# A change to a kernel

A Trainium2 kernel in raw Bass. Each change is traced through the code before it is run; then its result is given, and at the end why.

## The inputs

From the reference program:

~~~python
kernel_name = 'mk_seq_preln_d1_jaxref_r4_23bb2a'
~~~

The reference program's inputs, by name, type and shape:

~~~text
L0_attn_x: float32 [8, 512, 256]
L0_attn_Wq: float32 [256, 256]
L0_attn_bq: float32 [256]
L0_attn_Wk: float32 [256, 256]
L0_attn_bk: float32 [256]
L0_attn_Wv: float32 [256, 256]
L0_attn_bv: float32 [256]
L0_attn_Wo: float32 [256, 256]
L0_attn_bo: float32 [256]
L0_ffn_router_w: float32 [256, 8]
L0_ffn_router_b: float32 [8]
L0_ffn_w_c_fc: float32 [8, 256, 1024]
L0_ffn_b_c_fc: float32 [8, 1, 1024]
L0_ffn_w_gate: float32 [8, 256, 1024]
L0_ffn_b_gate: float32 [8, 1, 1024]
L0_ffn_w_c_proj: float32 [8, 1024, 256]
L0_ffn_b_c_proj: float32 [8, 1, 256]
~~~

## The kernel

This version passes the check below. Parts that the changes do not touch are left out, as marked.

~~~python
import concourse.bass as bass
from concourse import mybir
from contextlib import ExitStack
import numpy as np
F32 = mybir.dt.float32
F32R = mybir.dt.float32r
BF16 = mybir.dt.bfloat16
I32 = mybir.dt.int32
ALU = mybir.AluOpType
ACT = mybir.ActivationFunctionType
AXX = mybir.AxisListType.X
P = 128
BATCH, T, C = 8, 512, 256
TT = T // P
CK = C // P
HEADS, DH = 16, 16
GH = 4
NG = HEADS // GH
# ... lines 19 to 24 left out
E, K, HID = 8, 2, 1024
CAP = int(1.2 * K * T // E)
EROWS = BATCH * CAP
NSLOT = E * EROWS
# ... lines 29 to 43 left out
def wait(eng, sem, n):
    if isinstance(n, int) and n <= 0:
        return
    eng.wait_ge(sem, n)
# ... lines 48 to 51 left out
def there(b, first, last):
    return not isinstance(b, int) or first <= b <= last
# ... lines 54 to 58 left out
class Region:
    def __init__(self, nc, place):
        self.nc, (self.at, self.end) = nc, place
    def skip(self, size):
        self.at += size
    def take(self, name, shape, dt=F32):
        offset = self.at
        self.at += int(np.prod(shape[1:])) * (2 if dt == BF16 else 4)
        assert self.at <= self.end
        return self.nc.alloc_sbuf_tensor_at(name, shape, dt, offset=offset, align_bytes=4)[:]
# ... lines 69 to 73 left out
def attention_phase(nc, d, rt, block, outer):
    ctx = ExitStack()
    with ctx:
        def sb(name, shape, dt=F32):
            return ctx.enter_context(nc.sbuf_tensor(name, shape, dt))
        def sem(name):
            rt[name] = outer.enter_context(nc.semaphore(name))
            return rt[name]
        early, late, kept = (Region(nc, rt[name]) for name in ("early", "late", "kept"))
        rope_table = early.take("rope_table", [P, 2 * T])
        cos, sin = rope_table[:, COS:COS + T], rope_table[:, SIN:SIN + T]
        consts = kept.take("consts_sb", [P, NCONST - 2 * T])
# ... lines 86 to 91 left out
        tri_bf = kept.take("tri_bf", [P, P], BF16)
        ones_bf = kept.take("ones_bf", [P, P], BF16)
        zeros = early.take("zeros", [P, NSLOT * C // P // FILLS])
        wq = [early.take(f"wq_{part}", [P, CK, C], F32R) for part in ("hi", "lo")]
        wk = [early.take(f"wk_{part}", [P, CK, C], F32R) for part in ("hi", "lo")]
        wv = [early.take(f"wv_{part}", [P, CK, C], F32R) for part in ("hi", "lo")]
        wr = kept.take("wr", [P, CK, 32])
        bqk = sb("bqk", [P, 4])
        bv_all = sb("bv_all", [P, C])
        bo_all = kept.take("bo_all", [P, C])
        rb_all = kept.take("rb_all", [P, E])
        attn = late.take("attn", [P, TT, C])
        attnT = late.take("attnT", [P, CK, T])
        xr = late.take("xr", [P, TT, C])
        pv_sb = late.take("pv_sb", [P, T])
        wo = late.take("wo", [P, CK, C])
        hT = late.take("hT", [P, CK, T])
# ... lines 109 to 115 stand in the diff
        rs1 = sb("rs1", [P, 3, TT])
        xn = early.take("xn", [P, TT, C])
        xnT = [early.take(f"xnT_{part}", [P, CK, T], F32R) for part in ("hi", "lo")]
        qk_b = early.take("qk_b", [P, 2, T])
# ... lines 120 to 123 left out
        qst = sb("qst", [ROWS, NG, GH, T], F32R)
        kst = sb("kst", [ROWS, NG, GH, T], F32R)
# ... lines 126 to 128 left out
        rden = kept.take("rden", [P, TT, GH])
        stats2 = kept.take("stats2", [P, TT, 6])
        mv2 = kept.take("mv2", [P, TT, 2])
        rs2 = kept.take("rs2", [P, 3, TT])
        lgT = kept.take("lgT", [P, P])
        logits = kept.take("logits", [P, TT, E])
        top = kept.take("top", [P, 2, TT])
        picked = kept.take("picked", [P, 2, TT])
        eq = kept.take("eq", [P, TT, E])
        onehot = kept.take("onehot", [P, TT, K, E])
        onehot_bf = kept.take("onehot_bf", [P, TT, K, E], BF16)
        posm = kept.take("posm", [P, TT, K, E])
        pos = kept.take("pos", [P, TT, K])
# ... lines 142 to 148 stand in the diff
        pvb = ps[:, 6, :]
        misc = ps[:, 7, :]
        ld_const, ld_w = sem("ld_const"), sem("ld_w")
        ld_proj = [sem(f"ld_proj{i}") for i in range(3)]
        w_high = sem("w_high")
        ld_x, ld_xr, st_x1 = sem("ld_x"), sem("ld_xr"), sem("st_x1")
# ... lines 155 to 161 stand in the diff
        maxT_done, atT_done = sem("maxT_done"), sem("atT_done")
        xT_done, qk_done, v_done = sem("xT_done"), sem("qk_done"), sem("v_done")
        oT_done, o_done, hT_done = sem("oT_done"), sem("o_done"), sem("hT_done")
        lt_done, lg_done, pf_done = sem("lt_done"), sem("lg_done"), sem("pf_done")
# ... lines 166 to 171 left out
        mv1_done, mv2_done, xn_done, h_done = sem("mv1_done"), sem("mv2_done"), sem("xn_done"), sem("h_done")
# ... lines 173 to 176 left out
        dve_step, newton1, newton2 = sem("dve_step"), sem("newton1"), sem("newton2")
        hilo_half = sem("hilo_half")
        sp_passed, dve_passed, pool_passed = sem("sp_passed"), sem("dve_passed"), sem("pool_passed")
# ... lines 180 to 192 stand in the diff
        def bank_of(b, g, u):
            return ps[:, FIRST.index((g, u)), :] if isinstance(b, int) and b == -1 else misc
        def piece_there(b, g, kind):
            s = 4 * b + g
            return {
                "M": there(s, 1, 32) if isinstance(b, int) else True,
                "A": there(s, 3, 34) if isinstance(b, int) else True,
                "X": there(b, -1, 6), "Q": there(b, -1, 6), "V": there(b, -1, 6),
                "T": there(b, 1, 8), "O": there(b, 1, 8),
                "H": there(b, 2, 9), "L": there(b, 2, 9), "R": there(b, 2, 9), "F": there(b, 2, 9),
            }[kind]
        def freed(b, g, kind, n):
            return {
                "M": (negmax_out, 4 * b + g),
                "A": (at_out, 4 * b + g - 2),
                "X": (xl_out, 2 * b + 2 + n + 1),
                "Q": (qk_out, 4 * b + 4 + n + 1),
# ... lines 210 to 215 left out
                "F": (pf_out, b - 2 + 1),
            }[kind]
        def last_piece(b, g, u):
            if isinstance(b, int) and b == -1:
                return None
            keys = sorted(PIECES)
            at = keys.index((g, u))
            for back in range(1, 2 * len(keys)):
                k = at - back
                bb = b if k >= 0 else b - 1
                gg, uu = keys[k % len(keys)]
                kind, n = PIECES[gg, uu]
                if (not isinstance(bb, int) or bb >= -1) and piece_there(bb, gg, kind):
                    if isinstance(bb, int) and bb == -1 and kind not in "XQV":
                        continue
                    return freed(bb, gg, kind, n)
# ... lines 232 to 239 left out
        def in_pairs(bank):
            return ps[:, bank, :].rearrange("p (h k) -> p h k", h=2)
        def scores1(u, width):
# ... lines 243 to 248 stand in the diff
        @block.sync
        def _(sp):
            def load_x(b):
                wait(sp, xn_done, b)
                sp.dma_start(x_in[:], d["x"][bass.ts(b, T), :].rearrange("(t p) c -> p t c", p=P)).then_inc(ld_x, 16)
            def store_hilo(b, n):
                wait(sp, hilo_done, 4 * b + n + 1)
                dst = rt["qk"][b, n % 2, :, bass.ts(n // 2, P), :]
                sp.dma_start(dst.rearrange("h p t -> p h t"), hilo[:, n].bitcast(F32)).then_inc(st_hilo[n // 2], 16)
            def load_stack(b, g):
                wait_apart(sp, st_hilo[g // 2], 32 * (b + 1), sp_passed)
                wait_apart(sp, p2_done, TILES2 * (4 * b + g - 3), sp_passed)
                group = bass.ts(g, GH * DH)
# ... lines 262 to 275 left out
            def body_slot(b, g, u):
                if isinstance(b, int) and (b, g, u) in FIRST_LOAD_AT:
                    rt["load_first_weights"](sp, FIRST_LOAD_AT.index((b, g, u)))
                if u == 0 and g == 0 and there(b, 1, 6):
                    load_x(b + 1)
                if u == 0 and g < 3 and there(b, 1, 7):
# ... lines 282 to 288 stand in the diff
                    sp.dma_start(xr[:], d["x"][bass.ts(b - 1, T), :].rearrange("(t p) c -> p t c", p=P))\
                        .then_inc(ld_xr, 16)
                if (g, u) in ((1, 7), (2, 2), (2, 4), (3, 1)) and there(b, 0, 6):
                    store_hilo(b + 1, ((1, 7), (2, 2), (2, 4), (3, 1)).index((g, u)))
                if (g, u) == (3, 4) and there(b, 1, 8):
                    wait(sp, o_out, 2 * b)
                    sp.dma_start(rt["x1"][bass.ts(b - 1, T), :].rearrange("(t p) c -> p t c", p=P), x1[:])\
# ... lines 296 to 310 left out
            for g in range(1, NG):
# ... lines 312 to 320 left out
        def _(pe):
            mm = nc.tensor.matmul
            def free_banks(s, u, second):
                wait(pe, red_done, 8 * s + u - 1 if there(s, 0, 31) else 8 * 32)
# ... lines 325 to 335 left out
            def mask2(u):
                j = u // 2
                at = P * j - min(P * j, T - 2 * P)
# ... lines 339 to 379 left out
            def turn(dst, src_of, n):
                for k in range(n):
                    last = nc.tensor.transpose(dst[:, bass.ts(k, P)], src_of(k), ident)
                return last
            def piece(b, g, u):
# ... lines 385 to 387 left out
                s, misc = 4 * b + g, bank_of(b, g, u)
# ... lines 389 to 391 left out
                if kind == "M":
                    wait(pe, red_done, 8 * s)
                    nc.tensor.transpose(misc[0:TT * GH, 0:P], mx[:, (g - 1) % 2].rearrange("p h i -> p (h i)"), ident)\
                        .then_inc(maxT_done, 1)
                elif kind == "A":
                    wait(pe, pv_out, s - 2)
                    turn(misc, lambda k: pv_sb[:, bass.ts(k, P)], TT).then_inc(atT_done, 1)
                elif kind == "X":
                    wait(pe, xn_done, b + 2)
                    turn(misc, lambda k: xn[:, k, bass.ts(n, P)], TT).then_inc(xT_done, 1)
                elif kind == "Q":
                    wait(pe, xl_out, 2 * (b + 2))
                    product3(nc, misc, [([w[:, c, bass.ts(n // 2, P)] for w in (wq, wk)[n % 2]], [x[:, c, :] for x in xnT])
                                   for c in range(CK)]).then_inc(qk_done, 1)
                elif kind == "V":
                    for k in range(2):
                        last = product3(nc, misc[:, bass.ts(k, C)],
                                       [([x[:, c, bass.ts(2 * n + k, P)] for x in xnT], [w[:, c, :] for w in wv])
                                        for c in range(CK)])
                    last.then_inc(v_done, 1)
                elif kind == "T":
                    wait(pe, at_out, 4 * b)
                    turn(misc, lambda k: attn[:, k, bass.ts(n, P)], TT).then_inc(oT_done, 1)
                elif kind == "O":
                    wait(pe, oT_out, 2 * b)
                    for k in range(2):
                        for c in range(CK):
                            last = mm(misc[:, bass.ts(k, C)], attnT[:, c, bass.ts(2 * n + k, P)], wo[:, c, :],
                                      start=(c == 0), stop=(c == CK - 1))
# ... lines 421 to 427 stand in the diff
                        for k in range(TT):
                            last = mm(misc[32 * k:32 * k + 32, 0:P], wr[:, c, :], hT[:, c, bass.ts(k, P)],
                                      start=(c == 0), stop=(c == CK - 1))
                    last.then_inc(lt_done, 1)
                elif kind == "R":
                    wait(pe, lt_out, b - 1)
                    turn(misc, lambda k: lgT[:], 1).then_inc(lg_done, 1)
                elif kind == "F":
                    wait(pe, oh_done, b - 1)
                    out = misc[:, 0:TT * K * E].rearrange("p (t k e) -> p t k e", t=TT, k=K)
                    flat = misc[:, 0:TT * K * E]
                    mm(flat, tri_bf[:], onehot_bf[:].rearrange("p t k e -> p (t k e)"), start=True, stop=False)
                    for j in range(TT - 1):
                        mm(out[:, j + 1:TT].rearrange("p t k e -> p t (k e)"), ones_bf[:],
                           onehot_bf[:, j].rearrange("p k e -> p (k e)")
                           .rearrange("p (a n) -> p a n", a=1).to_broadcast([P, TT - 1 - j, K * E]),
# ... lines 444 to 448 left out
            def body(b):
                for g in range(4):
                    s = 4 * b + g
                    for u in range(SLOTS):
                        if (g, u) not in before_late(b):
                            continue
                        first, second = there(b, 0, 7), not isinstance(b, int) or 0 <= s - 2 <= 31
# ... lines 456 to 473 left out
            for g, u in FIRST:
                if PIECES[g, u][0] != "X":
                    pe.wait_ge(w_split, {("Q", 0): 1, ("Q", 1): 2, ("Q", 2): 1, ("Q", 3): 2}.get(PIECES[g, u], 3))
# ... lines 477 to 489 left out
        def _(act):
            A = nc.scalar.activation
            def exps(t, u):
                j, pr = u // 2, u % 2
                q0 = min(P * j, T - 2 * P)
                if u >= PAIRED:
# ... lines 496 to 498 left out
                    A(probs[:, j % 2, 2 * pr:2 * pr + 2, P * j:T],
# ... lines 500 to 502 left out
                for hh in range(2):
# ... lines 504 to 506 left out
                    A(probs[:, j % 2, 2 * pr + hh, P * j:T], ps[:, banks2(u)[hh], P * j - q0:T - q0], ACT.Exp,
                      scale=float(DH) ** -0.5).then_inc(exp_done, 1)
            def max_out(b, g):
                s = 4 * b + g
                wait(act, maxT_done, s)
                wait(act, p2_done, TILES2 * (s - 3) + 1)
# ... lines 513 to 519 stand in the diff
                    wait(act, atT_done, s - 3)
                    A(pv_sb[:], pvb, ACT.Copy).then_inc(pv_out, 1)
                if (g, u) in ((0, 7), (1, 0)) and piece_there(b, g, "X"):
                    n = g
                    wait(act, xT_done, 2 * b + 2 + n + 1)
                    wait(act, v_done, 2 * (b + 1))
                    A(xnT[0][:, n, :], bank_of(b, 0, 6 + n), ACT.Copy).then_inc(xT_out, 1)
                if (g, u - 1) in Q_AT and piece_there(b, g, "Q"):
                    n = Q_AT.index((g, u - 1))
# ... lines 529 to 532 left out
                    A(qk_b[:, n % 2, :], bank_of(b, g, u - 1), ACT.Identity, bias=bqk[:, part:part + 1])\
                        .then_inc(qk_out, 1)
                if (g, u) in ((2, 6), (2, 7)) and piece_there(b, g, "T"):
# ... lines 536 to 538 left out
                    A(attnT[:, n, :], misc, ACT.Copy).then_inc(oT_out, 1)
                if (g, u) in ((0, 2), (0, 3)) and there(b, 2, 9):
                    n = u - 2
                    wait(act, hT_done, 2 * (b - 2) + n + 1)
                    A(hT[:, n, :], misc, ACT.Copy).then_inc(hT_out, 1)
                if (g, u) == (0, 5) and there(b, 2, 9):
                    wait(act, lt_done, b - 1)
                    A(lgT[:], misc[:, 0:P], ACT.Copy).then_inc(lt_out, 1)
                if (g, u) == (1, 4) and there(b, 2, 9):
                    wait(act, dlt_done, b - 1)
                    A(ex[:], dlt[:], ACT.Exp).then_inc(ex_done, 1)
# ... lines 550 to 554 left out
            for n in range(CK):
                act.dma_start(bqk[:, n:n + 1], d["bq"][bass.ts(n, P)].rearrange("(p a) -> p a", a=1)).then_inc(ld_w, 16)
# ... lines 557 to 564 left out
            for i, (raw_w, w) in enumerate(((raw_q, wq), (raw_k, wk), (raw_v, wv))):
                act.wait_ge(ld_proj[i], 16)
                A(w[0], raw_w, ACT.Copy).then_inc(w_high, 1)
# ... lines 568 to 570 left out
            def first_hi(n):
                act.wait_ge(rope_done, n + 1)
                A(hilo[:, n, 0, :], rope_s[:, n % 2, :], ACT.Copy).then_inc(hilo_half, 1)
# ... lines 574 to 586 left out
        def _(dve):
# ... lines 588 to 607 left out
            def normalise(dst, src, mv, rs, done):
                for k in range(TT):
                    ins = V.tensor_scalar(dst[:, k, :], src[:, k, :], mv[:, k, 0:1], rs[:, 1, k:k + 1],
                                          ALU.subtract, ALU.mult)
                ins.then_inc(done, 1)
# ... lines 613 to 619 left out
            def route(chain, b, part):
                if part == 0:
                    wait(dve, lg_done, b - 1)
                    V.tensor_tensor(logits[:], misc[:, 0:P].rearrange("p (t r) -> p t r", t=TT)[:, :, 0:E],
                                    rb_all[:].unsqueeze(1).to_broadcast([P, TT, E]), ALU.add).then_inc(lg_out, 1)
# ... lines 625 to 629 left out
                chain(V.scalar_tensor_tensor(logits[:], onehot[:, :, 0, :], -3e38, logits[:], ALU.mult, ALU.add))
# ... lines 631 to 633 left out
            def probabilities(chain, b):
                wait(dve, ex_done, b - 1)
                pr = rt["prob"][:, bass.ts(b - 2, TT * K)].rearrange("p (t k) -> p t k", k=K)
                chain(V.tensor_scalar(dlt[:], ex[:], 1.0, None, ALU.add))
# ... lines 638 to 640 left out
            def slots(chain, b, part):
                if part == 0:
                    wait(dve, pf_done, b - 1)
                    V.tensor_tensor(posm[:], misc[:, 0:TT * K * E].rearrange("p (t k e) -> p t k e", t=TT, k=K),
                                    onehot[:], ALU.mult).then_inc(pf_out, 1)
                    return
                dve.wait_ge(pf_out, b - 1)
                chain(V.reduce_sum(pos[:], posm[:], AXX))
                chain(V.tensor_scalar(over[:], pos[:], float(CAP - 1), float(NSLOT), ALU.is_gt, ALU.mult))
                chain(V.tensor_scalar(pos[:], pos[:], float(CAP - 1), base[:, 0:1], ALU.min, ALU.add))
# ... lines 651 to 657 stand in the diff
                s = 4 * b + g
                if u == 4 and piece_there(b, g, "A"):
                    at = misc.rearrange("p (t h r) -> p t h r", t=TT, h=GH)
                    wait(dve, atT_done, s - 2)
                    chain(V.reciprocal(rden[:], at[:, :, :, DH]))
# ... lines 663 to 665 left out
                    V.tensor_tensor(attn[:, :, g3 * GH * DH:(g3 + 1) * GH * DH].rearrange("p t (h r) -> p t h r", h=GH),
                                    at[:, :, :, 0:DH], rden[:].unsqueeze(3).to_broadcast([P, TT, GH, DH]),
                                    ALU.mult).then_inc(at_out, 1)
                if (g, u) in ((0, 7), (1, 0)) and there(b, -1, 6):
# ... lines 670 to 674 left out
                if (g, u - 1) in V_AT and there(b, -1, 6):
                    n = V_AT.index((g, u - 1))
                    wait(dve, v_done, 2 * b + 2 + n + 1)
                    wait(dve, pv_done, 16 * b)
                    V.tensor_tensor(v_sb[:, (b + 1) % 2, 2 * n:2 * n + 2, :, 0:DH],
                                    bank_of(b, g, u - 1).rearrange("p (k h r) -> p k h r", k=2, h=HEADS),
                                    bv_all[:].rearrange("p (a h r) -> p a h r", a=1, h=HEADS).to_broadcast([P, 2, HEADS, DH]),
                                    ALU.add).then_inc(v_out, 1)
                if (g, u) in ((3, 2), (3, 3)) and piece_there(b, g, "O"):
# ... lines 684 to 687 left out
                    V.tensor_tensor(x1[:, 2 * n:2 * n + 2, :], misc.rearrange("p (k c) -> p k c", k=2),
                                    xr[:, 2 * n:2 * n + 2, :], ALU.add).then_inc(o_out, 1)
                if (g, u) == (1, 6) and there(b, 2, 9):
                    slots(chain, b, 0)
                if (g, u) in ((0, 6), (1, 1), (1, 2)) and there(b, 2, 9):
                    route(chain, b, ((0, 6), (1, 1), (1, 2)).index((g, u)))
                if there(b, 0, 7):
# ... lines 695 to 701 left out
                if (g, u) == (0, 0) and there(b, -1, 6):
                    wait(dve, ld_x, 16 * (b + 2))
                    layer_stats(chain, x_in, stats1, mv1, mv1_done)
                if (g, u) == (0, 5) and there(b, -1, 6):
                    wait(dve, rs1_done, b + 2)
                    wait(dve, xT_done, 2 * (b + 1))
# ... lines 708 to 714 stand in the diff
                    wait_apart(dve, qk_out, 4 * b + 4 + n + 1, dve_passed)
                    wait_apart(dve, hilo_done, 4 * b + 4 + n - 1, dve_passed)
                    chain(V.stream_shuffle(rope_s[:, n % 2, :], qk_b[:, n % 2, :], [i ^ GH for i in range(32)]))
                    V.tensor_tensor(rope_s[:, n % 2, :], rope_s[:, n % 2, :], sin, ALU.mult).then_inc(sin_done, 1)
                if (g, u) in ((1, 4), (1, 7), (2, 1), (2, 7)) and there(b, -1, 6):
                    n = ((1, 4), (1, 7), (2, 1), (2, 7)).index((g, u))
                    wait(dve, sin_done, 4 * b + 4 + n + 1)
                    wait(dve, cos_done, 4 * b + 4 + n + 1)
                    V.tensor_tensor(rope_s[:, n % 2, :], rope_c[:, n % 2, :], rope_s[:, n % 2, :], ALU.add)\
                        .then_inc(rope_done, 1)
                if (g, u) == (3, 3) and piece_there(b, g, "O"):
                    wait(dve, o_out, 2 * b)
# ... lines 727 to 735 stand in the diff
                    body_slot(chain, b, g, u)
                    if isinstance(b, int) and (b, g, u) in FIRST_SPLIT_AT:
                        rt["split_first_hi"](dve, FIRST_SPLIT_AT.index((b, g, u)))
                return chain if not there(b, -1, 7) else chain.k
# ... lines 740 to 785 left out
        def _(pool):
            G = nc.gpsimd
            def rsqrt(before, mv, rs, done, newton_step):
# ... lines 789 to 794 left out
                step(G.tensor_scalar(v, mv[:, :, 1], EPS, None, ALU.add))
                step(G.tensor_scalar(y.bitcast(I32), v.bitcast(I32), -0.5, RSQRT_MAGIC, ALU.mult, ALU.add))
                for it in range(3):
                    step(G.tensor_tensor(a, y, y, ALU.mult))
                    step(G.tensor_tensor(a, a, v, ALU.mult))
                    step(G.tensor_scalar(a, a, -0.5, 1.5, ALU.mult, ALU.add))
# ... lines 801 to 807 stand in the diff
                if (g, u) == (0, 1) and there(b, -1, 6):
                    wait(pool, mv1_done, b + 2)
                    wait_apart(pool, xn_done, b + 1, pool_passed)
                    rsqrt(b + 1, mv1, rs1, rs1_done, newton1)
                if (g, u) == (3, 4) and there(b, 1, 8):
                    wait(pool, mv2_done, b)
                    wait_apart(pool, h_done, b - 1, pool_passed)
                    rsqrt(b - 1, mv2, rs2, rs2_done, newton2)
                if (g, u - 1) in Q_AT and there(b, -1, 6):
                    n = Q_AT.index((g, u - 1))
                    wait(pool, qk_out, 4 * b + 4 + n + 1)
                    wait(pool, rope_done, 4 * b + 4 + n - 1)
                    G.tensor_tensor(rope_c[:, n % 2, :], qk_b[:, n % 2, :], cos, ALU.mult).then_inc(cos_done, 1)
                first = isinstance(b, int) and b == -1
                if (g, u) in ((1, 5), (2, 2)) and first:
                    n = ((1, 5), (2, 2)).index((g, u)) * 2
                    pool.wait_ge(hilo_half, n + 1)
                    wait(pool, hilo_done, n)
                    G.tensor_tensor(hilo[:, n, 1, :], rope_s[:, n % 2, :], hilo[:, n, 0, :].bitcast(F32),
                                    ALU.subtract).then_inc(hilo_done, 1)
                if (g, u) in ((1, 5), (2, 0), (2, 2), (2, 7)) and not first and there(b, 0, 6):
                    n = ((1, 5), (2, 0), (2, 2), (2, 7)).index((g, u))
                    wait(pool, rope_done, 4 * b + 4 + n + 1)
                    wait_apart(pool, st_hilo[n // 2], 32 * (b + 1), pool_passed)
                    G.tensor_scalar(hilo[:, n, 0, :], rope_s[:, n % 2, :], 1.0, 0.0, ALU.mult, ALU.add)\
                        .then_inc(hilo_half, 1)
                    pool.wait_ge(hilo_half, 4 * b + 4 + n + 1)
                    G.tensor_tensor(hilo[:, n, 1, :], rope_s[:, n % 2, :], hilo[:, n, 0, :].bitcast(F32),
                                    ALU.subtract).then_inc(hilo_done, 1)
                if (g, u) == (2, 1) and there(b, 1, 8):
# ... lines 838 to 852 stand in the diff
                pool.dma_start(flat[:, bass.ts(n, zeros.shape[1])], zeros[:]).then_inc(st_zero, 16)
            def body(b):
                for n, (g, u) in enumerate(before_late(b)):
                    body_slot(b, g, u)
                    if isinstance(b, int) and b < 2 and n % 5 == 3 and n < 30:
                        fill(6 * b + n // 5)
                    if isinstance(b, int) and (b, g, u) in FIRST_SPLIT_AT:
                        rt["split_first_lo"](pool, FIRST_SPLIT_AT.index((b, g, u)))
            pool.dma_start(kst[ZROW:ROWS].rearrange("r g h t -> r (g h t)"),
                          d["rows"][1:2].bitcast(F32R).to_broadcast([2, NG * GH * T])).then_inc(ld_ones, 16)
            pool.dma_start(qst[ZROW:MROW].rearrange("r g h t -> r (g h t)"), d["rows"][0:1].bitcast(F32R))\
                .then_inc(ld_ones, 16)
            G.memset(zeros[:], 0.0).then_inc(z_ready, 1)
# ... lines 866 to 869 left out
            pool.wait_ge(st_zero, 16 * FILLS)
# ... lines 871 to 875 left out
def channel_order(a):
    return a.reshape(*a.shape[:-1], NG, GH, DH).swapaxes(-1, -2).reshape(a.shape)
# ... lines 878 to 892 left out
def first_weights(nc, d, rt, outer):
    def sem(name):
        rt[name] = outer.enter_context(nc.semaphore(name))
        return rt[name]
# ... lines 897 to 905 left out
    def load_first_weights(sp, part):
        if part == 0:
            sp.wait_ge(rt["xn_done"], BATCH)
            sp.wait_ge(rt["v_done"], 2 * BATCH)
            sp.wait_ge(rt["v_out"], 2 * BATCH)
            sp.wait_ge(rt["st_zero"], 16 * FILLS)
            for c in range(CK):
                sp.wait_ge(rt[f"st_hilo{c}"], 32 * BATCH)
# ... lines 914 to 924 left out
    rt.update(load_weights=load_weights, load_first_weights=load_first_weights,
              split_first_hi=split_first_hi, split_first_lo=split_first_lo)
# ... lines 927 to 936 left out
def expert_phase(nc, d, rt, block):
    FULL = 3 * P
    BLK = ((0, FULL), (FULL, FULL), (2 * FULL, EROWS - 2 * FULL))
    WMAX = BLK[2][1]
    RING = 12
# ... lines 942 to 947 left out
    with ctx:
        def sb(name, shape, dt=F32):
            return ctx.enter_context(nc.sbuf_tensor(name, shape, dt))
        def sem(name):
            return ctx.enter_context(nc.semaphore(name))
# ... lines 953 to 980 left out
        NB = TT * K
# ... lines 982 to 992 left out
        got_low, got_high = ([sem(f"got_{kind}{b}") for b in range(BATCH)] for kind in ("low", "high"))
# ... lines 994 to 1025 left out
        def slots_at(name, e, off, size):
            return rt[name][bass.ds(e * EROWS + off, size), :]
# ... lines 1028 to 1031 left out
        def late_slots(engine, e, c):
            if isinstance(e, int) and e == 0:
                for at in LATE_SLOTS[engine].get(c, ()):
                    rt["late_slot"][engine](*at)
        @block.sync
        def _(sp):
            def load_rows(e, n, par):
                off, width = BLK[n]
                full = width // P
                sp.dma_start(rows[:, par, 0:full], slots_at("tok", e, off, full * P).rearrange("(k p) c -> p k c", p=P))\
                    .then_inc(ld_rows[par], 16)
                if width % P:
                    sp.dma_start(rows[0:width % P, par, full], slots_at("tok", e, off + full * P, width % P))\
                        .then_inc(ld_tail, 16)
            def load_bias(e, epar):
                sp.dma_start(b_proj[:, epar, :], d["bp"][e].to_broadcast([P, C])).then_inc(ld_bp[epar], 16)
            def store(e, n):
                for k, size in tiles(n):
                    q = TB[n] + k
                    wait(sp, tile_out, NTE * e + q + 1)
                    sp.dma_start(slots_at("o", e, BLK[n][0] + P * k, size), o_sb[0:size, q % OB, :]).then_inc(st_o[q % OB], 16)
            def body(half, par):
                e = 2 * half + par
                for n in range(3):
# ... lines 1056 to 1063 left out
                        rt["load_weights"](sp, e + 1, n, 1 - par)
                    e0, n0 = step_of(e, n - 1)
                    if real(e0):
                        store(e0, n0)
# ... lines 1068 to 1079 stand in the diff
            load_bias(0, 0)
            experts(sp, body)
            store(LAST, 2)
            for stored in st_o:
                sp.wait_ge(stored, 16 * NTE // OB * E)
            for stored in st_y:
                sp.wait_ge(stored, 16 * BATCH // len(y))
            sp.wait_ge(rt["st_x1"], 16 * BATCH)
        @block.tensor
        def _(pe):
            mm = nc.tensor.matmul
            def turn(e, half, epar, n, c):
                par = side(epar, n)
                if c == 0:
                    pe.wait_ge(ld_rows[par], 16 * nth_rows(half, epar, n) + 16)
                    if n == 2:
                        pe.wait_ge(ld_tail, 16 * e + 16)
                if not (isinstance(e, int) and 3 * e + n < 1):
                    pe.wait_ge(xl_done, 2 * (3 * e + n - 1) + c + 1)
                for k, size in tiles(n):
                    last = nc.tensor.transpose(ps[:, TURN + c, P * k:P * k + size], rows[0:size, par, k, bass.ts(c, P)],
                                               ident[0:size, 0:size])
                last.then_inc(turned, 1)
            def up(e, n, par, hc):
# ... lines 1104 to 1109 left out
                for kind, bank, free, done in ((0, FC, fc_out, fc_done), (1, GATE, gated_done, gate_done)):
# ... lines 1111 to 1113 left out
                    product3(nc, ps[:, bank + hc % 2, 0:width],
                            [([w_[:, c, bass.ts(hc, P)] for w_ in w], [x[:, sd, c, 0:width] for x in (xh, xl)])
                             for c in range(CK)]).then_inc(done, 1)
            def project(e, n, par):
                if n == 0:
                    pe.wait_ge(w_ready, 3 * e + 3)
                    if isinstance(e, int) and e == 0:
                        pe.wait_ge(rt["pv_out"], NG * BATCH)
                        pe.wait_ge(rt["pf_out"], BATCH)
# ... lines 1123 to 1164 left out
        def _(act):
            A = nc.scalar.activation
            def silu(e, n, hc):
# ... lines 1168 to 1175 left out
                A(hid[:, hc % 2, 0:width], gated[:, hc % 2, 0:width], ACT.Silu).then_inc(hid_done, 1)
            def batch_rows(name, b):
                return name[bass.ts(b, T), :].rearrange("(t p) c -> p t c", p=P)
            def load_y(b):
                if b == 0:
                    act.wait_ge(w_ready, 3 * E)
                    act.wait_ge(rt["st_x1"], 16 * BATCH)
                if b >= len(y):
                    act.wait_ge(st_y[b % len(y)], 16)
                act.dma_start(y[b % len(y)], batch_rows(rt["x1"], b)).then_inc(ld_y[b % len(y)], 16)
# ... lines 1186 to 1223 left out
        def _(dve):
# ... lines 1225 to 1236 left out
            def hid_lo(n, hc):
                u = 8 * (3 * LAST + n) + hc
                n, hc = (n, hc) if hc >= 0 else (n - 1, HK - 1)
                width, at = BLK[n][1], (8 * n + hc) % RING
# ... lines 1241 to 1244 left out
            def sort_entries():
# ... lines 1246 to 1252 left out
                V.tensor_scalar(in_turn[:, 0], in_turn[:, 1], -1.0, 1.0, ALU.mult, ALU.add).then_inc(sort_step, 1)
                dve.wait_ge(sort_step, 3)
                for k in range(2):
# ... lines 1256 to 1258 left out
                    V.tensor_tensor(share[:, k], share[:, k], part[:], ALU.add).then_inc(sort_step, 1)
# ... lines 1260 to 1273 left out
            def tiles_out(e, half, n, par):
                if n == 0:
                    dve.wait_ge(ld_bp[par], 16 * half + 16)
                for k, size in tiles(n):
# ... lines 1278 to 1283 left out
                    V.tensor_tensor(o_sb[0:size, q % OB, :], ps[0:size, PROJ + q % 2, 0:C], b_proj[0:size, par, :],
                                    ALU.add).then_inc(tile_out, 1)
            def body(half, par):
                e = 2 * half + par
                for n in range(3):
                    width = BLK[n][1]
                    for hc in range(HK):
# ... lines 1291 to 1295 left out
                        V.scalar_tensor_tensor(gated[:, hc % 2, 0:width], ps[:, GATE + hc % 2, 0:width],
                                               b_gate[:, e, hc:hc + 1], fc[:, hc % 2, 0:width],
                                               ALU.add, ALU.mult).then_inc(gated_done, 1)
# ... lines 1299 to 1321 left out
        def _(pool):
            G = nc.gpsimd
            def hid_lo(e, n, hc):
# ... lines 1325 to 1328 left out
                width, at = BLK[n][1], (8 * n + hc) % RING
                pool.wait_ge(ah_done, u + 1)
                G.tensor_tensor(al[:, at, 0:width], hid[:, hc % 2, 0:width], ah[:, at, 0:width].bitcast(F32),
                                ALU.subtract).then_inc(al_done, 1)
            def body(half, par):
# ... lines 1334 to 1337 left out
                for n in range(3):
                    for hc in range(HK):
# ... lines 1340 to 1342 left out
                        if ahead:
                            if isinstance(e, int) and e == 0:
                                if (n, hc) == (0, 0):
                                    pool.wait_ge(rt["pv_done"], 4 * NG * BATCH)
                                if (n, hc) == (1, 0):
                                    pool.wait_ge(rt["o_out"], 2 * BATCH)
# ... lines 1349 to 1356 stand in the diff
                                    pool.wait_ge(gate_done, 24 * e)
                                if n == 2 and not (isinstance(e, int) and e < 1):
                                    pool.wait_ge(proj_done, NTE * e)
                                if not isinstance(e, int):
                                    pool.sem_inc(pool_passed, 1)
                            G.tensor_scalar(w_hi[1 - par][n][:, cols], src, 1.0, 0.0, ALU.mult, ALU.add)\
                                .then_inc(w_split, 1)
                        hid_lo(e, n, hc - 1)
                        if ahead:
                            pool.wait_ge(w_split, 8 * (3 * e + n) + hc + 1)
                            ins = G.tensor_tensor(w_lo[1 - par][n][:, cols], src,
# ... lines 1368 to 1377 left out
            def gather(b, k):
# ... lines 1379 to 1386 left out
                for t in range(TT):
                    col = b * TT + t
                    G.indirect_dma_start(
                        out=buf[:, t, :], out_offset=None, in_=rt["o"][0:there_now],
                        in_offset=bass.IndirectOffsetOnAxis(ap=row_of[:, k, col:col + 1], axis=0),
                        bounds_check=there_now - 1, oob_is_err=False).then_inc((got_low, got_high)[k][b], 16)
# ... lines 1393 to 1401 left out
def build(nc, d):
    ctx = ExitStack()
    with ctx:
        def dram(name, shape):
            return nc.dram_tensor(name, shape, F32, kind="Internal").ap()
        rt = {
# ... lines 1408 to 1416 left out
            "ps": ctx.enter_context(nc.psum_tensor("ps", [P, 8, T], F32)),
# ... lines 1418 to 1453 left out
~~~

## The check

Each version is built for the chip and then run in the instruction-level simulator with its race detector on. The run must end, and the outputs must be finite and agree with the reference within bounds. A version can fail by a data race, a semaphore race, a deadlock, NaN or inf, wrong values, a read of memory that it has not written, or a refusal by the build. The simulator fills memory that was never written with NaN and refuses most reads of bytes that still belong to an earlier tile.

## Change 1, to the kernel above

~~~diff
--- before.py
+++ after.py
@@ -109,7 +109,7 @@
         x1 = late.take("x1", [P, TT, C])
         raw_q, raw_k = (late.take(f"raw_{side}", [P, CK, C]) for side in "qk")
         raw_v = Region(nc, (late.at, late.end)).take("raw_v", [P, CK, C])
-        hn = late.take("hn", [P, TT, C])
+        hn = Region(nc, (late.at - 4 * CK * C * 2, late.end)).take("hn", [P, 2, TT, C])
         x_in = early.take("x_in", [P, TT, C])
         stats1 = sb("stats1", [P, TT, 6])
         mv1 = sb("mv1", [P, TT, 2])
@@ -142,7 +142,7 @@
         over = kept.take("over", [P, TT, K])
         slot_f = kept.take("slot_f", [P, TT, K])
         base = kept.take("base", [P, 1])
-        put_at = kept.take("put_at", [P, TT * K], I32)
+        put_at = kept.take("put_at", [P, 2, TT * K], I32)
         dlt = kept.take("dlt", [P, TT])
         ex = kept.take("ex", [P, TT])
         ps = rt["ps"]
@@ -155,7 +155,8 @@
         st_hilo = [sem(f"st_hilo{c}") for c in range(CK)]
         ld_stack = [sem(f"ld_stack{g}") for g in range(NG)]
         ld_max = sem("ld_max")
-        st_zero, st_tok = sem("st_zero"), sem("st_tok")
+        st_zero = sem("st_zero")
+        st_tok = rt["st_tok"] = [sem(f"st_tok{i}") for i in range(2)]
         made, z_ready = sem("made"), sem("z_ready")
         ld_ones, wr_set = sem("ld_ones"), sem("wr_set")
         p1_done, p2_done, pv_done = sem("p1_done"), sem("p2_done"), sem("pv_done")
@@ -180,13 +181,14 @@
         PIECES = {
             (0, 0): ("M", 0), (0, 1): ("H", 0), (0, 2): ("H", 1), (0, 3): ("A", 0), (0, 4): ("L", 0), (0, 5): ("R", 0),
             (0, 6): ("X", 0), (0, 7): ("X", 1),
-            (1, 0): ("M", 0), (1, 1): ("Q", 0), (1, 3): ("A", 0), (1, 4): ("Q", 1), (1, 5): ("F", 0),
+            (1, 1): ("Q", 0), (1, 2): ("M", 0), (1, 3): ("A", 0), (1, 4): ("Q", 1), (1, 5): ("F", 0),
             (1, 6): ("Q", 2),
-            (2, 0): ("M", 0), (2, 1): ("Q", 3), (2, 3): ("A", 0), (2, 4): ("V", 0), (2, 5): ("T", 0),
+            (2, 1): ("Q", 3), (2, 2): ("M", 0), (2, 3): ("A", 0), (2, 4): ("V", 0), (2, 5): ("T", 0),
             (2, 6): ("T", 1),
             (3, 0): ("M", 0), (3, 1): ("O", 0), (3, 2): ("O", 1), (3, 3): ("A", 0),
             (3, 5): ("V", 1),
         }
+        M_AT = tuple(next(u for gg, u in PIECES if gg == g and PIECES[gg, u][0] == "M") for g in range(NG))
         V_AT = ((2, 4), (3, 5))
         Q_AT = ((1, 1), (1, 4), (1, 6), (2, 1))
         FIRST = [at for at in sorted(PIECES) if PIECES[at][0] in "XQV"]
@@ -243,6 +245,10 @@
             if u >= PAIRED:
                 return [ps[:, bank, 0:width] for bank in banks1(u)]
             return [in_pairs(banks1(u)[0])[:, hh, 0:width] for hh in range(2)]
+        def slots_at(b):
+            return (3, 1) if b < BATCH else (2, 1)
+        def scatters_at(b):
+            return ((3, 2), (3, 3), (3, 6), (3, 7)) if b < BATCH else ((2, 1), (2, 3), (2, 4), (2, 6))
         def before_late(b):
             return [(g, u) for g in range(NG) for u in range(SLOTS)
                     if not (isinstance(b, int) and b == BATCH) or (g, u) < LATE_FROM]
@@ -282,7 +288,7 @@
                     load_stack(b, g + 1)
                 if u == 0 and g == 3 and there(b, 0, 6):
                     load_stack(b + 1, 0)
-                if u == 1 and piece_there(b, g, "M"):
+                if u == M_AT[g] + 1 and piece_there(b, g, "M"):
                     send_max(b, g)
                 if (g, u) == (1, 4) and there(b, 1, 8):
                     wait(sp, o_out, 2 * (b - 1))
@@ -421,7 +427,7 @@
                     last.then_inc(o_done, 1)
                 elif kind == "H":
                     wait(pe, h_done, b - 1)
-                    turn(misc, lambda k: hn[:, k, bass.ts(n, P)], TT).then_inc(hT_done, 1)
+                    turn(misc, lambda k: hn[:, b % 2, k, bass.ts(n, P)], TT).then_inc(hT_done, 1)
                 elif kind == "L":
                     wait(pe, hT_out, 2 * (b - 1))
                     for c in range(CK):
@@ -513,7 +519,7 @@
                 A(negmax[:, (g - 1) % 2, :], misc[0:TT * GH, 0:P], ACT.Copy, scale=-1.0).then_inc(negmax_out, 1)
             def body_slot(b, g, u):
                 s = 4 * b + g
-                if u == 1 and piece_there(b, g, "M"):
+                if u == M_AT[g] + 1 and piece_there(b, g, "M"):
                     max_out(b, g)
                 if u == 2 and (not isinstance(b, int) or 0 <= s - 3 <= 31):
                     wait(act, pv_done, 4 * (s - 2))
@@ -651,7 +657,8 @@
                 chain(V.scalar_tensor_tensor(slot_f[:], picked[:].rearrange("p k t -> p t k"), -float(EROWS),
                                              pos[:], ALU.mult, ALU.add))
                 chain(V.tensor_copy(rt["slot"][:, bass.ts(b - 2, TT * K)], slot_f[:].rearrange("p t k -> p (t k)")))
-                V.tensor_tensor(put_at[:].rearrange("p (t k) -> p t k", k=K), slot_f[:], over[:], ALU.add)\
+                wait(dve, st_tok[b % 2], 16 * 8 * ((b - 2) // 2))
+                V.tensor_tensor(put_at[:, b % 2].rearrange("p (t k) -> p t k", k=K), slot_f[:], over[:], ALU.add)\
                     .then_inc(put_done, 1)
                 chain(V.tensor_scalar(base[:], base[:], float(CAP), None, ALU.add))
             def body_slot(chain, b, g, u):
@@ -708,7 +715,7 @@
                     normalise(xn, x_in, mv1, rs1, xn_done)
                 if (g, u) == (2, 6) and there(b, 2, 9):
                     probabilities(chain, b)
-                if (g, u) == (2, 1) and there(b, 2, 9):
+                if (g, u) == slots_at(b) and there(b, 2, 9):
                     slots(chain, b, 1)
                 if (g, u) in ((1, 3), (1, 6), (2, 0), (2, 5)) and there(b, -1, 6):
                     n = ((1, 3), (1, 6), (2, 0), (2, 5)).index((g, u))
@@ -727,9 +734,9 @@
                     layer_stats(chain, x1, stats2, mv2, mv2_done)
                 if (g, u) == (3, 7) and piece_there(b, g, "O"):
                     wait(dve, rs2_done, b)
-                    wait(dve, st_tok, 16 * 8 * (b - 1))
-                    wait(dve, hT_done, 2 * (b - 1))
-                    normalise(hn, x1, mv2, rs2, h_done)
+                    wait(dve, st_tok[(b - 1) % 2], 16 * 8 * ((b - 1) // 2))
+                    wait(dve, hT_done, 2 * (b - 2))
+                    normalise(hn[:, (b - 1) % 2], x1, mv2, rs2, h_done)
             def body(b):
                 chain = Chain(b)
                 for g, u in before_late(b):
@@ -801,7 +808,6 @@
                     if it < 2:
                         step(G.tensor_tensor(y, y, a, ALU.mult))
                 G.tensor_tensor(y, y, a, ALU.mult).then_inc(done, 1)
-            SCATTER_AT = ((2, 1), (2, 3), (2, 4), (2, 6))
             NEWTON = 13
             def body_slot(b, g, u):
                 s = 4 * b + g
@@ -838,15 +844,15 @@
                     wait(pool, ld_xr, 16 * b)
                     G.tensor_tensor(xr[:], xr[:], bo_all[:].unsqueeze(1).to_broadcast([P, TT, C]), ALU.add)\
                         .then_inc(xr_done, 1)
-                if (g, u) in SCATTER_AT and there(b, 2, 9):
+                if (g, u) in scatters_at(b) and there(b, 2, 9):
                     for n in range(2):
-                        scatter(b, 2 * SCATTER_AT.index((g, u)) + n)
+                        scatter(b, 2 * scatters_at(b).index((g, u)) + n)
             def scatter(b, n):
                 if n == 0:
                     wait_apart(pool, put_done, b - 1, pool_passed)
-                G.indirect_dma_start(out=rt["tok"], out_offset=bass.IndirectOffsetOnAxis(ap=put_at[:, n:n + 1], axis=0),
-                                     in_=hn[:, n // K, :], in_offset=None, bounds_check=NSLOT - 1, oob_is_err=False)\
-                    .then_inc(st_tok, 16)
+                G.indirect_dma_start(out=rt["tok"], out_offset=bass.IndirectOffsetOnAxis(ap=put_at[:, b % 2, n:n + 1], axis=0),
+                                     in_=hn[:, b % 2, n // K, :], in_offset=None, bounds_check=NSLOT - 1, oob_is_err=False)\
+                    .then_inc(st_tok[b % 2], 16)
             def fill(n):
                 flat = rt["tok"].rearrange("n c -> (n c)").rearrange("(p x) -> p x", p=P)
                 pool.wait_ge(z_ready, 1)
@@ -1068,12 +1074,14 @@
                     late_slots("sp", e, 8 * n + HK - 1)
                     if last_rows:
                         sp.wait_ge(turned, 2)
-                        sp.wait_ge(rt["st_tok"], 16 * NB * BATCH)
+                        for landed in rt["st_tok"]:
+                            sp.wait_ge(landed, 16 * NB * BATCH // 2)
                         load_rows(e2, n2, side(par, n + 1))
                     if n == 0 and real(e + 1):
                         load_bias(e + 1, 1 - par)
             sp.wait_ge(rt["pv_done"], 4 * NG * BATCH)
-            sp.wait_ge(rt["h_done"], BATCH - 1)
+            for landed in rt["st_tok"]:
+                sp.wait_ge(landed, 16 * NB * (BATCH // 2 - 1))
             load_rows(0, 0, 0)
             sp.dma_start(b_fc[:], d["bf"]).then_inc(ld_once, 16)
             sp.dma_start(b_gate[:], d["bg"]).then_inc(ld_once, 16)
@@ -1349,8 +1357,8 @@
                                 if (n, hc) == (2, 0):
                                     pool.wait_ge(rt["lt_done"], BATCH)
                                     pool.wait_ge(rt["st_x1"], 16 * BATCH)
-                                if (n, hc) == (2, 4):
-                                    pool.wait_ge(rt["st_tok"], 16 * NB * BATCH)
+                                    for landed in rt["st_tok"]:
+                                        pool.wait_ge(landed, 16 * NB * BATCH // 2)
                             if hc == 0:
                                 pool.wait_ge(ld_raw[(3 * (1 - par) + n) % 2], 16 * nth_weights(half + par, 1 - par, n) + 16)
                                 if n < 2 and not (isinstance(e, int) and e < 1):
~~~

### Trace

1. The hunks in order:
   - `hn` becomes `[P, 2, TT, C]` in its own `Region`, starting `4*CK*C*2` bytes below `late.at`.
   - `put_at` becomes `[P, 2, TT*K]`.
   - `st_tok` becomes a list of two semaphores.
   - In `PIECES`, M moves from (1,0) to (1,2) and from (2,0) to (2,2). `M_AT` is new.
   - `slots_at` and `scatters_at` are new.
   - SP's `send_max` and ACT's `max_out` now follow `M_AT`.
   - PE's H piece reads `hn[:, b % 2]`.
   - DVE's put gains a wait and a parity index.
   - The place of `slots(..., 1)` changes.
   - The waits before `normalise(hn...)` change.
   - The scatter places and operands change.
   - The expert phase's SP waits split into two, and its `h_done` wait is replaced.
   - Pool's `st_tok` wait moves from (2,4) to (2,0).

2. Space. `raw_q` and `raw_k` take CK*C*4 = 2048 bytes each, and 4*2*256*2 = 4096, so `hn` starts exactly at `raw_q`. Its size is 2*4*256*4 = 8192, so it ends at `late.at`+4096. The old `hn` ran from `late.at` for 4096 bytes, which is the same end. `late.at` no longer advances. The printed takes that follow are `early`, `kept` or `sb`; a few declarations are left out. `put_at` grows by 32 bytes.

3. Does `hn` overwrite raw weights still in use? The first `hn` write is at b=1, (3,7). The raw weights are read by the first splits, and PE waits `w_split` for them before Q and V of b=-1. DVE reaches b=1 only through `v_done` and later pieces. `raw_v` already lay under the old `hn` by the same chain. Closed.

4. `hn` parity. At body b DVE writes `hn[(b-1)%2]`. Body b+1 scatters and transposes from `hn[(b+1)%2]`, the same half. The previous readers of that half are the scatter and H of b-1.
   - Scatter waits: b=1 and b=2 give 0. At b=3, `st_tok[0]` ≥ 128 covers scatter 2. At b=4, `st_tok[1]` ≥ 128 covers scatter 3. At b=8, `st_tok[1]` ≥ 384 covers scatters 3, 5 and 7.
   - H waits: H starts at b=2 with two increments, so through b-1 the count is 2(b-2), the number written.

   Every reuse is covered.

5. `put_at` parity. Before body b writes it, scatter b-2 must have landed. The wait is 128*((b-2)//2): 0 for b=2 and 3, 128 for b=4 and 5, 384 for b=8 and 9. Those equal all earlier batches of that parity. Scatter b is issued only after `put_done`, which follows this wait, so two batches of one parity are never in flight on one semaphore. The Trainium skill's DMA page warns that in-flight DMAs sharing a semaphore can satisfy each other's partial counts. Here every threshold is a whole total of everything issued so far, so no early fill can meet it.

6. Scatter timing. For b<8 DVE puts at (3,1) and Pool scatters at (3,2), (3,3), (3,6) and (3,7), giving n = 0..7. `put_done` reaches b-1 in DVE's slot (3,1), before any DVE wait on Pool's `rs2_done` at (3,7). Pool's rsqrt at (3,4) waits for `mv2_done`, which DVE makes without needing a scatter of the same b. For b≥8 the places are unchanged, so the deferred slots keep their content. `probabilities` at (2,6) now precedes `slots` part 1; it touches `dlt`, `ex` and `prob`, while part 1 uses `posm`, `pos`, `over`, `slot_f` and `base`. The next user of `posm` is the following body.

7. M at (1,2) and (2,2). Can PE and ACT lock on the shared `misc` bank? PE's M waits for Q's `qk_out`, which ACT produces in slot 2 after its u==2 copy. H0 at (0,1) followed by H1 at (0,2) has the same shape: PE in slot 2 waits for an ACT output made in ACT's slot 2, after the same pv copy. A at (1,3) waits for `negmax_out`, made by ACT at the head of slot 3; H1 to A at (0,3) also waits for ACT's slot 3. DVE frees A at u==4. `last_piece` uses sorted keys, so the bank waits follow the new order, and no slot holds two pieces.

8. Is the maximum late? M at s handles group s-1, and pass 2 at s works on group s-2, so the value is used at s+1. Sending at slot 3 of s precedes that. `maxT_done` and `negmax_out` still rise once per s, so the thresholds hold. `mx[(g-1)%2]` is rewritten only at s+1; DVE's guard is in left-out lines but counts the same increments.

9. Expert start. CAP = int(153.6) = 153. Block 0 covers rows 0..383 and block 1 rows 384..767, reaching batch 5 (rows 765 on). SP waits both semaphores ≥ 16*8*3 = 384, meaning bodies 2, 4, 6 and 3, 5, 7, which is batches 0..5. That equals what `h_done` ≥ 7 implied before. `h_done` ≥ 7 itself still follows, since `pv_done` = 128 comes after PE's H at b=8, which waits for it. The last rows wait for 16*8*8//2 = 512 each, four bodies of each parity.

10. Pool's wait at (2,0). The n=2 weight has 8 column chunks of 1024 bytes, 8192 in all. The old `hn` was guarded from chunk 4; it now starts 4096 bytes lower, four chunks, so chunk 0 is the right guard. Could Pool wait for its own later scatters? SP loads the last block only after `st_tok` is full, and PE needs those rows for `up` of n=2. Pool's `hid_lo(e, 2, 0)` in step (2,1) depends on that. So the old code already had to issue b=9's scatters by about (2,0). The exact late-slot table is left out, but a cycle is not indicated.

11. Is b ever symbolic? `there`, `wait` and many `isinstance(b, int)` guards allow it, while `st_tok[b % 2]` indexes a Python list and `b < BATCH` is unguarded. A register expression there would stop the build. The loops that call `body` are left out, and no printed line passes a non-integer b in the attention phase. This stays a risk, not a finding.

12. Both scatter parities may write `tok` at once, but batches own different rows, and eight unordered scatters of one batch already coexist. The riskiest new access is DVE's write of `hn[:, (b-1)%2]` while the other half scatters; `wait(dve, st_tok[(b - 1) % 2], 16 * 8 * ((b - 1) // 2))` closes it. The forecast is a pass, with the unseen loop form and late-slot table as the residual doubt.

Verdict before the run: it passes the check (chance of passing: 70 in 100).

### Result

The version passed the check. It also gave the right result on a Trainium2 chip.

## Why change 1 passed

A near version failed with a semaphore race:

~~~text
SemaphoreRace: DVE (I-7019) waits for semaphore $121 st_tok >= 128, which can be met by Pool (I-8205) (incremented it to 16), Pool (I-8208) (incremented it to 32), Pool (I-8211) (incremented it to 48), Pool (I-8214) (incremented it to 64), Pool (I-8246) (incremented it to 80), Pool (I-8249) (incremented it to 96), Pool (I-8252) (incremented it to 112), Pool (I-8255) (incremented it to 128) and also by Pool (I-8322) (incremented it to 144), Pool (I-8325) (incremented it to 160), Pool (I-8328) (incremented it to 176), Pool (I-8331) (incremented it to 192), Pool (I-8363) (incremented it to 208), Pool (I-8366) (incremented it to 224), Pool (I-8369) (incremented it to 240), Pool (I-8372) (increme [cut]
~~~

From that version to this one (the hunks that bear on the fault; one other is left out):

~~~diff
--- before.py
+++ after.py
@@ -156,5 +156,6 @@
         ld_stack = [sem(f"ld_stack{g}") for g in range(NG)]
         ld_max = sem("ld_max")
-        st_zero, st_tok = sem("st_zero"), sem("st_tok")
+        st_zero = sem("st_zero")
+        st_tok = rt["st_tok"] = [sem(f"st_tok{i}") for i in range(2)]
         made, z_ready = sem("made"), sem("z_ready")
         ld_ones, wr_set = sem("ld_ones"), sem("wr_set")
@@ -657,5 +658,5 @@
                                              pos[:], ALU.mult, ALU.add))
                 chain(V.tensor_copy(rt["slot"][:, bass.ts(b - 2, TT * K)], slot_f[:].rearrange("p t k -> p (t k)")))
-                wait(dve, st_tok, 16 * 8 * (b - 3))
+                wait(dve, st_tok[b % 2], 16 * 8 * ((b - 2) // 2))
                 V.tensor_tensor(put_at[:, b % 2].rearrange("p (t k) -> p t k", k=K), slot_f[:], over[:], ALU.add)\
                     .then_inc(put_done, 1)
@@ -734,5 +735,5 @@
                 if (g, u) == (3, 7) and piece_there(b, g, "O"):
                     wait(dve, rs2_done, b)
-                    wait(dve, st_tok, 16 * 8 * (b - 2))
+                    wait(dve, st_tok[(b - 1) % 2], 16 * 8 * ((b - 1) // 2))
                     wait(dve, hT_done, 2 * (b - 2))
                     normalise(hn[:, (b - 1) % 2], x1, mv2, rs2, h_done)
@@ -852,5 +853,5 @@
                 G.indirect_dma_start(out=rt["tok"], out_offset=bass.IndirectOffsetOnAxis(ap=put_at[:, b % 2, n:n + 1], axis=0),
                                      in_=hn[:, b % 2, n // K, :], in_offset=None, bounds_check=NSLOT - 1, oob_is_err=False)\
-                    .then_inc(st_tok, 16)
+                    .then_inc(st_tok[b % 2], 16)
             def fill(n):
                 flat = rt["tok"].rearrange("n c -> (n c)").rearrange("(p x) -> p x", p=P)
@@ -1074,10 +1075,12 @@
                     if last_rows:
                         sp.wait_ge(turned, 2)
-                        sp.wait_ge(rt["st_tok"], 16 * NB * BATCH)
+                        for landed in rt["st_tok"]:
+                            sp.wait_ge(landed, 16 * NB * BATCH // 2)
                         load_rows(e2, n2, side(par, n + 1))
                     if n == 0 and real(e + 1):
                         load_bias(e + 1, 1 - par)
             sp.wait_ge(rt["pv_done"], 4 * NG * BATCH)
-            sp.wait_ge(rt["h_done"], BATCH - 1)
+            for landed in rt["st_tok"]:
+                sp.wait_ge(landed, 16 * NB * (BATCH // 2 - 1))
             load_rows(0, 0, 0)
             sp.dma_start(b_fc[:], d["bf"]).then_inc(ld_once, 16)
~~~

The riskiest place is the reuse of a half of `hn` or `put_at` while an indirect DMA still reads it. Body b's `.then_inc(st_tok[b % 2], 16)` counts only scatters of its own parity.

The wait `wait(dve, st_tok[b % 2], 16 * 8 * ((b - 2) // 2))` asks for 128 at b=4 and 384 at b=8. Each is the full total of the earlier scatters of that parity. Body b's scatters follow `put_done`, which comes after this wait, so no later increment can fill the count. The wait before `normalise(hn[:, (b - 1) % 2], ...)` asks `st_tok[0]` for 128 at b=3, body 2's eight scatters.

The near version counted both parities on one semaphore. At b=4 the put waited for `16 * 8 * (b - 3)` = 128 with body 3's scatters possibly in flight. At b=3 `16 * 8 * (b - 2)` is also 128, after body 3's scatters could have been issued. The message shows eight increments to 128 and further ones from 144. It does not say which of these two waits I-7019 is.

The rule comes from the message: a wait must not be reachable by different increments that are ordered neither after the wait nor after the increments it counts. The Trainium skill's DMA page gives the physical reason: engine completions of a later DMA can fill the count before the earlier DMA lands.

SP's new wait for 384 is safe too, because body 8's and body 9's puts wait for 384 on their own semaphore first.

The trace in hindsight. The forecast was right. Steps 4 and 5 decided it: they recounted the waits per parity and found each DVE threshold to be a full total.

One false number, in step 9: "CAP = int(153.6) = 153". The code floors first: 1.2 * 2 * 512 = 1228.8, and `// E` gives 153.0. The CAP of 153 and the row ranges stand.

Step 9 did not test whether later increments could meet SP's 384; the puts of bodies 8 and 9 close that.

Step 8's guard on `mx`, step 10's weight layout and late-slot order, and step 11's loop form rested on left-out lines. The pass settles that this build accepts the indexing and that this program neither deadlocks nor races in the simulator. The right result on the chip is separate evidence.

To carry over. When a buffer fed to DMAs is doubled and its wait is relaxed by one round, check that every increment of that semaphore which the wait does not count is ordered after the wait or after the increments it counts. If a later round shares it with neither order, the count does not prove that the earlier round landed.
